# A change to a kernel

A Trainium2 kernel in Tile for eight cores. Each change is traced through the code before it is run; then its result is given, and at the end why.

## The inputs

From the reference program:

~~~python
kernel_name = 'mk_seq_postln_d1_jaxref_r4_360aa1'
_drawn_inputs = setup_float32
def setup_float32(seed: int=0):
    np.random.seed(seed)
    _w = jnp.asarray
    def _L0_attn_setup():
        import math
        import jax, jax.numpy as jnp
        import numpy as np
        EPS_SUM = 1e-07
        EPS_NORM = 1e-12
        def _l2norm(x, axis):
            n = jnp.sqrt(jnp.sum(x * x, axis=axis, keepdims=True))
            return x / jnp.maximum(n, EPS_NORM)
        key = jax.random.key(0)
        ks = jax.random.split(key, 5)
        b, N, C = (4, 1024, 256)
        x = jax.random.normal(ks[0], (b, N, C), dtype=jnp.float32)
        Wqkv = jax.random.normal(ks[1], (C, 3 * C), dtype=jnp.float32) / math.sqrt(C)
        bqkv = jax.random.normal(ks[2], (3 * C,), dtype=jnp.float32) * 0.01
        Wln = jax.random.normal(ks[3], (C, C), dtype=jnp.float32) / math.sqrt(C)
        bln = jax.random.normal(ks[4], (C,), dtype=jnp.float32) * 0.01
        return {'x': x, 'Wqkv': Wqkv, 'bqkv': bqkv, 'Wln': Wln, 'bln': bln}
    _L0_attn_in = _L0_attn_setup()
    def _L0_ffn_setup():
        import jax, jax.numpy as jnp
        import numpy as np
        B, S, D = (4, 1024, 256)
        E, H = (16, 128)
        key = jax.random.key(0)
        k0, k1, k2, k3 = jax.random.split(key, 4)
        std = 1.0 / np.sqrt(D)
        input_tensor = jax.random.normal(k0, (B, S, D), dtype=jnp.float32)
        expert_sel = jax.random.normal(k1, (E, D), dtype=jnp.float32) * std
        keys = jax.random.normal(k2, (E, D, H), dtype=jnp.float32) * std
        values = jax.random.normal(k3, (E, H, D), dtype=jnp.float32) * (1.0 / np.sqrt(E * H))
        return {'input_tensor': input_tensor, 'expert_sel': expert_sel, 'keys': keys, 'values': values}
    _L0_ffn_in = _L0_ffn_setup()
    _d = {'L0_attn_x': _L0_attn_in['x'], 'L0_attn_Wqkv': _L0_attn_in['Wqkv'], 'L0_attn_bqkv': _L0_attn_in['bqkv'], 'L0_attn_Wln': _L0_attn_in['Wln'], 'L0_attn_bln': _L0_attn_in['bln'], 'L0_ffn_expert_sel': _L0_ffn_in['expert_sel'], 'L0_ffn_keys': _L0_ffn_in['keys'], 'L0_ffn_values': _L0_ffn_in['values']}
    _x0 = _d['L0_attn_x']
    _d['L0_attn_x'] = jax.random.normal(jax.random.fold_in(jax.random.key(0), 1), (8, 1024, 256), dtype=_x0.dtype)
    del _x0
    return _d
def setup_float32(seed=0):
    import zlib
    import numpy as np
    out = dict(_drawn_inputs(seed))
    spreads = {}
    factors = {'L0_attn_bln': 8.0}
    for name, (base, spread) in spreads.items():
        noise = np.random.default_rng([zlib.crc32(name.encode()), seed]).standard_normal(out[name].shape)
        drawn = base * np.exp(spread * noise) if base else spread * noise
        out[name] = jnp.asarray(drawn.astype(out[name].dtype))
    for name, factor in factors.items():
        out[name] = (out[name] * factor).astype(out[name].dtype)
    return out
def setup_inputs():
    return {k: jnp.asarray(v).astype(jnp.bfloat16) for k, v in setup_float32(0).items()}
~~~

## The kernel

This version passes the check below. Lines that stand in the diff are not repeated here, as marked.

~~~python
import concourse.bass as bass
import concourse.tile as tile
from concourse import mybir
from concourse.libnrt import PhysicalAddress, logical_to_physical_core_id
from concourse.replica_groups import get_dma_mask_from_physical
P = 128
N = 1024
# ... lines 8 to 14 stand in the diff
ALU = mybir.AluOpType
def input_shard_spec():
    return {"L0_attn_x": (("core_a", "core_b", "hbm"), None, None)}
def _phys(arm, rank):
    base = arm.logical - arm.logical % 8
    return logical_to_physical_core_id(base + rank, arm.node_id_4, trn_type="TRN2")
def kernel(tc, ins, outs):
    nc = tc.nc
    x = ins["L0_attn_x"]
    wqkv = ins["L0_attn_Wqkv"]
    bqkv = ins["L0_attn_bqkv"]
    wln = ins["L0_attn_Wln"]
    bln = ins["L0_attn_bln"]
    esel = ins["L0_ffn_expert_sel"]
    keys = ins["L0_ffn_keys"]
    values = ins["L0_ffn_values"]
# ... lines 31 to 142 stand in the diff
            nc.scalar.activation(out=k2[:], in_=ps[:], func=ACT.Square, accum_out=s[:])
            b = wk.tile([P, 1], FP, name="kb")
            nc.vector.tensor_scalar(out=b[:], in0=s[:], scalar1=1e-7, scalar2=None, op0=ALU.add)
# ... lines 146 to 310 stand in the diff
~~~

## The check

Each version is built for the chip and then run in the instruction-level simulator with its race detector on. The run must end, and the outputs must be finite and agree with the reference within bounds. A version can fail by a data race, a semaphore race, a deadlock, NaN or inf, wrong values, a read of memory that it has not written, or a refusal by the build. The simulator fills memory that was never written with NaN and refuses most reads of bytes that still belong to an earlier tile. Tile gives a tile its slot at its first write; tiles of one tag take their slots in the order in which the code first writes them, while other ready work may be reordered; a deadlock over slots is found when the kernel is built. The race detector takes semaphore waits and drains, with what follows from them, as order. Queue order serves between TensorE's matmuls and transposes, except in the row-tile case below; on another engine it does not order a compute instruction's write after an earlier compute instruction's read, whatever the distance. It also counts as data races, when nothing orders them, two engines on one PSUM bank and 32-partition quadrant, reads included; two matmuls from different row tiles of one tiling mode into one bank and quadrant; and two Pool instructions in which different Q7 cores both read or both write the same 16 partitions, the cores being counted from each operand's start partition. A wait on an engine's compute instruction covers its earlier compute instructions. Most reads of SBUF or PSUM bytes last written under another tensor's name are refused, padding included.

## Change 1, to the kernel above

~~~diff
--- before.py
+++ after.py
@@ -8,7 +8,8 @@
 C = 256
 T = N // P
 E = 16
-NPIECE = 4
+G = 4
+PIECES = ((0, 2), (2, 2), (4, 2), (6, 1), (7, 1))
 BF = mybir.dt.bfloat16
 FP = mybir.dt.float32
 ACT = mybir.ActivationFunctionType
@@ -31,112 +32,103 @@
     out = outs[0]
     with (
         tc.sbuf_pool(name="cst", bufs=1) as cst,
-        tc.sbuf_pool(name="wk", bufs=3) as wk,
+        tc.sbuf_pool(name="wk", bufs=8) as wk,
         tc.psum_pool(name="pb", bufs=4) as pb,
         tc.tile_pool(name="dr", bufs=1, space=bass.MemoryType.DRAM) as dr,
     ):
-        x_sb = cst.tile([P, T, C], BF, name="x_sb")
-        w_sb = cst.tile([P, 2, 768], BF, name="w_sb")
+        x_sb = [cst.tile([P, 2, C], BF, name=f"x_sb{g}") for g in range(G)]
+        wq_sb = cst.tile([P, 2, C], BF, name="wq_sb")
+        wk_sb = cst.tile([P, 2, C], BF, name="wk_sb")
+        wv_sb = cst.tile([P, 2, C], BF, name="wv_sb")
         wln_sb = cst.tile([P, 2, C], BF, name="wln_sb")
-        brow = cst.tile([P, 768], BF, name="brow")
+        brow = cst.tile([P, 512], BF, name="brow")
         browc = cst.tile([P, 512], BF, name="browc")
         bvcol = cst.tile([P, 2], BF, name="bvcol")
         blnb = cst.tile([P, C], BF, name="blnb")
         es_sb = cst.tile([P, C], BF, name="es_sb")
-        keys_sb = cst.tile([P, E, 2, P], BF, name="keys_sb")
-        val_sb = cst.tile([P, E, C], BF, name="val_sb")
-        nc.vector.memset(browc[:], 0.0)
+        keys_sb = [cst.tile([P, 4, 2, P], BF, name=f"keys_sb{j}") for j in range(4)]
+        val_sb = [cst.tile([P, 4, C], BF, name=f"val_sb{j}") for j in range(4)]
+        xd = x[0].rearrange("(p t) c -> p t c", t=T)
+        wd = wqkv[:, :].rearrange("(p k) n -> p k n", k=2)
+        kd = keys[:, :, :].rearrange("e (p k) h -> p e k h", k=2)
+        vd = values[:, :, :].rearrange("e h d -> h e d")
         nc.vector.memset(es_sb[:], 0.0)
-        xv_ = x[0].rearrange("(p t) c -> p t c", t=T)
-        for j in range(2):
-            nc.sync.dma_start(out=x_sb[:, 4 * j:4 * j + 4, :], in_=xv_[:, 4 * j:4 * j + 4, :])
-        nc.scalar.dma_start(out=w_sb[:], in_=wqkv[:, :].rearrange("(p k) n -> p k n", k=2))
-        nc.scalar.dma_start(out=wln_sb[:], in_=wln[:, :].rearrange("(p k) n -> p k n", k=2))
-        nc.sync.dma_start(out=brow[0:1, :], in_=bqkv[:].rearrange("(o n) -> o n", o=1))
-        nc.sync.dma_start(out=bvcol[:], in_=bqkv[512:768].rearrange("(p k) -> p k", k=2))
-        nc.sync.dma_start(out=blnb[:], in_=bln[:].rearrange("(o n) -> o n", o=1).to_broadcast([P, C]))
+        nc.scalar.dma_start(out=wk_sb[:], in_=wd[:, :, C:2 * C])
+        nc.sync.dma_start(out=x_sb[0][:], in_=xd[:, 0:2, :])
+        nc.sync.dma_start(out=x_sb[1][:], in_=xd[:, 2:4, :])
+        nc.scalar.dma_start(out=brow[0:1, :], in_=bqkv[0:512].rearrange("(o n) -> o n", o=1))
+        nc.gpsimd.dma_start(out=bvcol[:], in_=bqkv[512:768].rearrange("(p k) -> p k", k=2))
+        nc.gpsimd.dma_start(out=blnb[:], in_=bln[:].rearrange("(o n) -> o n", o=1).to_broadcast([P, C]))
+        nc.sync.dma_start(out=wv_sb[:], in_=wd[:, :, 2 * C:3 * C])
+        nc.sync.dma_start(out=wln_sb[:], in_=wln[:, :].rearrange("(p k) n -> p k n", k=2))
+        nc.sync.dma_start(out=x_sb[2][:], in_=xd[:, 4:6, :])
+        nc.sync.dma_start(out=x_sb[3][:], in_=xd[:, 6:8, :])
+        nc.sync.dma_start(out=wq_sb[:], in_=wd[:, :, 0:C])
         nc.sync.dma_start(out=es_sb[0:E, :], in_=esel[:, :])
-        kv_ = keys[:, :, :].rearrange("e (p k) h -> p e k h", k=2)
-        vv_ = values[:, :, :].rearrange("e h d -> h e d")
         for j in range(4):
-            nc.sync.dma_start(out=keys_sb[:, 4 * j:4 * j + 4], in_=kv_[:, 4 * j:4 * j + 4])
+            nc.sync.dma_start(out=keys_sb[j][:], in_=kd[:, 4 * j:4 * j + 4])
         for j in range(4):
-            nc.sync.dma_start(out=val_sb[:, 4 * j:4 * j + 4], in_=vv_[:, 4 * j:4 * j + 4])
+            nc.sync.dma_start(out=val_sb[j][:], in_=vd[:, 4 * j:4 * j + 4])
         ident = cst.tile([P, P], BF, name="ident")
         nc.gpsimd.memset(ident[:], 0.0)
         nc.gpsimd.affine_select(out=ident[:], in_=ident[:], compare_op=ALU.not_equal, fill=1.0,
                                 base=0, pattern=[[-1, P]], channel_multiplier=1)
+        row0 = cst.tile([P, P], BF, name="row0")
+        nc.vector.memset(browc[:], 0.0)
+        nc.vector.memset(row0[:], 0.0)
+        nc.vector.memset(row0[0:1, :], 1.0)
         ones = cst.tile([P, 1], BF, name="ones")
-        nc.gpsimd.memset(ones[:], 1.0)
-        row0 = cst.tile([P, P], BF, name="row0")
-        nc.gpsimd.memset(row0[:], 0.0)
-        nc.gpsimd.memset(row0[0:1, :], 1.0)
+        nc.vector.memset(ones[:], 1.0)
         eps5 = cst.tile([P, 1], FP, name="eps5")
-        nc.gpsimd.memset(eps5[:], 1e-5)
-        mhalf = cst.tile([P, 1], FP, name="mhalf")
-        nc.gpsimd.memset(mhalf[:], -0.5)
-        wsum = cst.tile([P, 2, 2], FP, name="wsum")
-        wqk = cst.tile([P, 2, 512], BF, name="wqk")
-        nc.vector.reduce_sum(out=wsum[:], in_=w_sb[:, :, 0:512].rearrange("p k (g c) -> p k g c", g=2),
-                             axis=mybir.AxisListType.X)
-        nc.vector.tensor_scalar(out=wsum[:], in0=wsum[:], scalar1=1.0 / C, scalar2=None, op0=ALU.mult)
-        for k in range(2):
-            for g in range(2):
-                nc.vector.tensor_scalar(out=wqk[:, k, g * C:(g + 1) * C], in0=w_sb[:, k, g * C:(g + 1) * C],
-                                        scalar1=wsum[:, k, g:g + 1], scalar2=None, op0=ALU.subtract)
-        bsum = cst.tile([1, 2], FP, name="bsum")
-        nc.vector.reduce_sum(out=bsum[:], in_=brow[0:1, 0:512].rearrange("p (g c) -> p g c", g=2),
-                             axis=mybir.AxisListType.X)
-        nc.vector.tensor_scalar(out=bsum[:], in0=bsum[:], scalar1=1.0 / C, scalar2=None, op0=ALU.mult)
-        for g in range(2):
-            nc.vector.tensor_scalar(out=browc[0:1, g * C:(g + 1) * C], in0=brow[0:1, g * C:(g + 1) * C],
-                                    scalar1=bsum[:, g:g + 1], scalar2=None, op0=ALU.subtract)
-        bvrep = cst.tile([P, 2, P], BF, name="bvrep")
-        nc.vector.tensor_copy(out=bvrep[:], in_=bvcol[:].unsqueeze(2).to_broadcast([P, 2, P]))
-        xb = cst.tile([P, T, C], FP, name="xb")
-        for t in range(T):
-            nc.gpsimd.tensor_tensor(out=xb[:, t, :], in0=x_sb[:, t, :], in1=blnb[:], op=ALU.add)
-        xT = cst.tile([P, 2, N], BF, name="xT")
-        for g in range(2):
+        nc.vector.memset(eps5[:], 1e-5)
+        mhalf = cst.tile([P, 2], FP, name="mhalf")
+        nc.vector.memset(mhalf[:], -0.5)
+        selp = [cst.tile([P, P], BF, name=f"selp{g}") for g in range(G)]
+        for g in range(G):
+            nc.gpsimd.memset(selp[g][:], 0.0)
+        dum = cst.tile([P, 2], FP, name="dum")
+        nc.scalar.activation(out=dum[:, 0:1], in_=eps5[:], func=ACT.Sqrt)
+        junk = cst.tile([P, C], BF, name="junk")
+        def center(dst, src, name, on_act):
+            sm = cst.tile([P, 2], FP, name=f"{name}_sum")
+            if on_act:
+                for k in range(2):
+                    nc.scalar.activation(out=junk[:], in_=src[:, k, :], func=ACT.Identity, accum_out=sm[:, k:k + 1])
+            else:
+                nc.vector.reduce_sum(out=sm[:], in_=src[:], axis=mybir.AxisListType.X)
+            nc.vector.tensor_scalar(out=sm[:], in0=sm[:], scalar1=1.0 / C, scalar2=None, op0=ALU.mult)
+            for k in range(2):
+                nc.vector.tensor_scalar(out=dst[:, k, :], in0=src[:, k, :], scalar1=sm[:, k:k + 1], scalar2=None,
+                                        op0=ALU.subtract)
+        def center_row(g):
+            sl = slice(g * C, (g + 1) * C)
+            sm = cst.tile([1, 1], FP, name=f"brow_sum{g}")
+            nc.vector.reduce_sum(out=sm[:], in_=brow[0:1, sl], axis=mybir.AxisListType.X)
+            nc.vector.tensor_scalar(out=sm[:], in0=sm[:], scalar1=1.0 / C, scalar2=None, op0=ALU.mult)
+            nc.vector.tensor_scalar(out=browc[0:1, sl], in0=brow[0:1, sl], scalar1=sm[:], scalar2=None,
+                                    op0=ALU.subtract)
+        wkc = cst.tile([P, 2, C], BF, name="wkc")
+        wqc = cst.tile([P, 2, C], BF, name="wqc")
+        xT = [cst.tile([P, 2, 512], BF, name=f"xT{h}") for h in range(2)]
+        def xtrans(h):
             ps = pb.tile([P, 2, 512], BF, name="psT", tag="tr", bufs=2)
             for tt in range(4):
                 for k in range(2):
-                    nc.tensor.transpose(ps[:, k, tt * P:(tt + 1) * P], x_sb[:, 4 * g + tt, k::2], ident[:])
-            nc.vector.tensor_copy(out=xT[:, :, g * 512:(g + 1) * 512], in_=ps[:])
-        psb = pb.tile([P, 2], FP, name="psb", tag="big", bufs=4)
-        for cb in range(2):
-            nc.tensor.matmul(psb[:, cb:cb + 1], browc[:, cb * P:(cb + 1) * P], row0[:, 0:1],
-                             start=True, stop=True)
-        bq = cst.tile([P, 2], FP, name="bq")
-        nc.vector.tensor_copy(out=bq[:], in_=psb[:])
-        pst = pb.tile([P, 2, C], BF, name="pst", tag="tr", bufs=2)
-        for kj in range(2):
-            for ki in range(2):
-                nc.tensor.transpose(pst[:, kj, ki * P:(ki + 1) * P], w_sb[:, ki, 512 + kj:768:2], ident[:])
-        wvT = cst.tile([P, 2, C], BF, name="wvT")
-        nc.vector.tensor_copy(out=wvT[:], in_=pst[:])
-        wvp = cst.tile([P, 2, C], BF, name="wvp")
-        for ki in range(2):
-            psw = pb.tile([P, C], FP, name="psw", tag="big", bufs=4)
-            for kj in range(2):
-                nc.tensor.matmul(psw[:], wvT[:, kj, ki * P:(ki + 1) * P], wln_sb[:, kj, :],
-                                 start=kj == 0, stop=kj == 1)
-            nc.vector.tensor_copy(out=wvp[:, ki, :], in_=psw[:])
-        bvb = cst.tile([P, C], FP, name="bvb")
-        psv = pb.tile([P, C], FP, name="psv", tag="big", bufs=4)
-        for kj in range(2):
-            nc.tensor.matmul(psv[:], bvrep[:, kj, :], wln_sb[:, kj, :], start=kj == 0, stop=kj == 1)
-        nc.vector.tensor_copy(out=bvb[:], in_=psv[:])
+                    nc.tensor.transpose(ps[:, k, tt * P:(tt + 1) * P], x_sb[2 * h + tt // 2][:, tt % 2, k::2],
+                                        ident[:])
+            nc.vector.tensor_copy(out=xT[h][:, 0, :], in_=ps[:, 0, :])
+            nc.scalar.copy(out=xT[h][:, 1, :], in_=ps[:, 1, :])
         k2n = cst.tile([P, T, C], BF, name="k2n")
         k4n = cst.tile([P, T, C], BF, name="k4n")
         vb = cst.tile([P, T, C], BF, name="vb")
+        xb = cst.tile([P, T, C], FP, name="xb")
         xv = cst.tile([P, T, C], FP, name="xv")
-        pskv = [pb.tile([P, C], FP, name=f"pskv{i}", tag=f"acc{i}", bufs=1) for i in range(2)]
-        psks = pb.tile([P, 2], FP, name="psks", tag="tr", bufs=2)
+        def xt(t, k):
+            return xT[t // 4][:, k, (t % 4) * P:(t % 4 + 1) * P]
         def kstage(t):
             ps = pb.tile([P, C], FP, name="psk", tag="big", bufs=4)
             for k in range(2):
-                nc.tensor.matmul(ps[:], xT[:, k, t * P:(t + 1) * P], wqk[:, k, C:2 * C], start=k == 0, stop=False)
+                nc.tensor.matmul(ps[:], xt(t, k), wkc[:, k, :], start=k == 0, stop=False)
             nc.tensor.matmul(ps[:], row0[:], browc[:, C:2 * C], start=False, stop=True)
             k2 = wk.tile([P, C], BF, name="k2")
             s = wk.tile([P, 1], FP, name="ks")
@@ -146,165 +138,291 @@
             nc.vector.reciprocal(out=b[:], in_=b[:])
             nc.vector.tensor_scalar(out=k2n[:, t, :], in0=k2[:], scalar1=b[:], scalar2=None, op0=ALU.mult)
             nc.scalar.activation(out=k4n[:, t, :], in_=k2n[:, t, :], func=ACT.Square)
+        bvb = cst.tile([P, C], FP, name="bvb")
+        wvp = cst.tile([P, 2, C], BF, name="wvp")
         def vstage(t):
             ps = pb.tile([P, C], FP, name="psvv", tag="big", bufs=4)
             for k in range(2):
-                nc.tensor.matmul(ps[:], xT[:, k, t * P:(t + 1) * P], wvp[:, k, :], start=k == 0, stop=k == 1)
+                nc.tensor.matmul(ps[:], xt(t, k), wvp[:, k, :], start=k == 0, stop=k == 1)
             nc.vector.tensor_tensor(out=vb[:, t, :], in0=ps[:], in1=bvb[:], op=ALU.add)
             nc.gpsimd.tensor_tensor(out=xv[:, t, :], in0=vb[:, t, :], in1=xb[:, t, :], op=ALU.add)
+        def xbstage(t):
+            nc.gpsimd.tensor_tensor(out=xb[:, t, :], in0=x_sb[t // 2][:, t % 2, :], in1=blnb[:], op=ALU.add)
+        center(wkc, wk_sb, "wk", True)
+        xtrans(0)
+        center_row(1)
+        kstage(0)
+        kstage(1)
+        pst = pb.tile([P, 2, C], BF, name="pst", tag="tr", bufs=2)
+        for kj in range(2):
+            for ki in range(2):
+                nc.tensor.transpose(pst[:, kj, ki * P:(ki + 1) * P], wv_sb[:, ki, kj::2], ident[:])
+        wvT = cst.tile([P, 2, C], BF, name="wvT")
+        nc.vector.tensor_copy(out=wvT[:], in_=pst[:])
+        kstage(2)
+        kstage(3)
+        for ki in range(2):
+            psw = pb.tile([P, C], FP, name="psw", tag="big", bufs=4)
+            for kj in range(2):
+                nc.tensor.matmul(psw[:], wvT[:, kj, ki * P:(ki + 1) * P], wln_sb[:, kj, :],
+                                 start=kj == 0, stop=kj == 1)
+            nc.vector.tensor_copy(out=wvp[:, ki, :], in_=psw[:])
+        bvrep = cst.tile([P, 2, P], BF, name="bvrep")
+        nc.gpsimd.tensor_copy(out=bvrep[:], in_=bvcol[:].unsqueeze(2).to_broadcast([P, 2, P]))
+        psv = pb.tile([P, C], FP, name="psv", tag="big", bufs=4)
+        for kj in range(2):
+            nc.tensor.matmul(psv[:], bvrep[:, kj, :], wln_sb[:, kj, :], start=kj == 0, stop=kj == 1)
+        nc.vector.tensor_copy(out=bvb[:], in_=psv[:])
+        for t in range(T):
+            xbstage(t)
+        xtrans(1)
+        center(wqc, wq_sb, "wq", False)
+        center_row(0)
+        psb = pb.tile([P, 2], FP, name="psb", tag="big", bufs=4)
+        for cb in range(2):
+            nc.tensor.matmul(psb[:, cb:cb + 1], browc[:, cb * P:(cb + 1) * P], row0[:, 0:1],
+                             start=True, stop=True)
+        bq = cst.tile([P, 2], FP, name="bq")
+        nc.vector.tensor_copy(out=bq[:], in_=psb[:])
+        pskv = [pb.tile([P, C], FP, name=f"pskv{i}", tag=f"acc{i}", bufs=1) for i in range(2)]
+        psks = pb.tile([P, 2], FP, name="psks", tag="tr", bufs=2)
         def kvstage(t):
             for cb in range(2):
                 nc.tensor.matmul(pskv[cb][:], k2n[:, t, cb * P:(cb + 1) * P], vb[:, t, :],
                                  start=t == 0, stop=t == T - 1)
+        def ksstage(t):
             for cb in range(2):
                 nc.tensor.matmul(psks[:, cb:cb + 1], k4n[:, t, cb * P:(cb + 1) * P], ones[:],
                                  start=t == 0 and cb == 0, stop=t == T - 1 and cb == 1, skip_group_check=True)
-        for t in range(T):
-            kstage(t)
-            vstage(t)
-            if t >= 2:
-                kvstage(t - 2)
-        q2T = cst.tile([P, 2, N], BF, name="q2T")
-        q4T = cst.tile([P, 2, N], BF, name="q4T")
-        def qstage(h):
-            for cb in range(2):
-                ps = pb.tile([P, 512], FP, name="psq", tag="big", bufs=4)
-                for k in range(2):
-                    nc.tensor.matmul(ps[:], wqk[:, k, cb * P:(cb + 1) * P], xT[:, k, h * 512:(h + 1) * 512],
-                                     start=k == 0, stop=k == 1)
-                nc.scalar.activation(out=q2T[:, cb, h * 512:(h + 1) * 512], in_=ps[:], func=ACT.Square,
-                                     bias=bq[:, cb:cb + 1])
-            sl = slice(h * 512, (h + 1) * 512)
-            nc.vector.tensor_tensor(out=q4T[:, :, sl], in0=q2T[:, :, sl], in1=q2T[:, :, sl], op=ALU.mult)
+        q2T = [cst.tile([P, 2, 512], BF, name=f"q2T{h}") for h in range(2)]
+        q4T = [cst.tile([P, 2, 512], BF, name=f"q4T{h}") for h in range(2)]
+        def qstage(h, cb):
+            ps = pb.tile([P, 512], FP, name="psq", tag="big", bufs=4)
+            for k in range(2):
+                nc.tensor.matmul(ps[:], wqc[:, k, cb * P:(cb + 1) * P], xT[h][:, k, :], start=k == 0, stop=k == 1)
+            nc.scalar.activation(out=q2T[h][:, cb, :], in_=ps[:], func=ACT.Square, bias=bq[:, cb:cb + 1])
+            nc.vector.tensor_tensor(out=q4T[h][:, cb, :], in0=q2T[h][:, cb, :], in1=q2T[h][:, cb, :], op=ALU.mult)
         alpha = cst.tile([P, T], FP, name="alpha")
         def astage(h):
             ps = pb.tile([P, 4], FP, name="ps4", tag="tr", bufs=2)
             for tt in range(4):
-                t = 4 * h + tt
                 for cb in range(2):
-                    nc.tensor.matmul(ps[:, tt:tt + 1], q4T[:, cb, t * P:(t + 1) * P], ones[:],
+                    nc.tensor.matmul(ps[:, tt:tt + 1], q4T[h][:, cb, tt * P:(tt + 1) * P], ones[:],
                                      start=cb == 0, stop=cb == 1)
             a = alpha[:, 4 * h:4 * h + 4]
             nc.scalar.activation(out=a, in_=ps[:], func=ACT.Sqrt)
             nc.vector.tensor_scalar(out=a, in0=a, scalar1=1e-19, scalar2=None, op0=ALU.max)
             nc.vector.reciprocal(out=a, in_=a)
-        qstage(0)
-        kvstage(T - 2)
-        kvstage(T - 1)
+        vstage(0)
+        kstage(4)
+        kvstage(0)
+        ksstage(0)
+        vstage(1)
+        kstage(5)
+        kvstage(1)
+        ksstage(1)
+        vstage(2)
+        kstage(6)
+        kvstage(2)
+        ksstage(2)
+        vstage(3)
+        kstage(7)
+        kvstage(3)
+        ksstage(3)
+        qstage(0, 0)
+        vstage(4)
+        ksstage(4)
+        ksstage(5)
+        kvstage(4)
+        qstage(0, 1)
+        vstage(5)
+        ksstage(6)
+        ksstage(7)
         gam = cst.tile([P, 2], FP, name="gam")
         nc.scalar.activation(out=gam[:], in_=psks[:], func=ACT.Sqrt)
         nc.vector.tensor_scalar(out=gam[:], in0=gam[:], scalar1=1e-12, scalar2=32.0, op0=ALU.max, op1=ALU.mult)
         nc.vector.reciprocal(out=gam[:], in_=gam[:])
+        kvstage(5)
+        vstage(6)
+        kvstage(6)
+        vstage(7)
+        qstage(1, 0)
+        kvstage(7)
+        astage(0)
         kvs = cst.tile([P, 2, C], BF, name="kvs")
-        for cb in range(2):
-            nc.scalar.activation(out=kvs[:, cb, :], in_=pskv[cb][:], func=ACT.Identity, scale=gam[:, cb:cb + 1])
-        astage(0)
-        qstage(1)
-        x1 = cst.tile([P, T, C], BF, name="x1")
-        x1T = cst.tile([P, 2, N], BF, name="x1T")
-        def ln1(t):
-            ps = pb.tile([P, C], FP, name="pst2", tag="big", bufs=4)
-            for cb in range(2):
-                nc.tensor.matmul(ps[:], q2T[:, cb, t * P:(t + 1) * P], kvs[:, cb, :], start=cb == 0, stop=cb == 1)
-            r = wk.tile([P, C], FP, name="r")
-            nc.vector.scalar_tensor_tensor(out=r[:], in0=ps[:], scalar=alpha[:, t:t + 1], in1=xv[:, t, :],
+        nc.scalar.activation(out=kvs[:, 0, :], in_=pskv[0][:], func=ACT.Identity, scale=gam[:, 0:1])
+        nc.vector.tensor_scalar(out=kvs[:, 1, :], in0=pskv[1][:], scalar1=gam[:, 1:2], scalar2=None, op0=ALU.mult)
+        qstage(1, 1)
+        r16 = cst.tile([P, T, C], BF, name="r16")
+        rs = cst.tile([P, T], FP, name="rs")
+        rT = [cst.tile([P, 2, 2 * P], BF, name=f"rT{g}") for g in range(G)]
+        def t2stage(g):
+            ps = pb.tile([P, 2, C], FP, name="pst2", tag="big", bufs=4)
+            for i in range(2):
+                t = 2 * g + i
+                for cb in range(2):
+                    nc.tensor.matmul(ps[:, i, :], q2T[t // 4][:, cb, (t % 4) * P:(t % 4 + 1) * P], kvs[:, cb, :],
+                                     start=cb == 0, stop=cb == 1)
+            for i in range(2):
+                t = 2 * g + i
+                r = wk.tile([P, C], FP, name="r")
+                m = wk.tile([P, 1], FP, name="m")
+                nc.vector.scalar_tensor_tensor(out=r[:], in0=ps[:, i, :], scalar=alpha[:, t:t + 1],
+                                               in1=xv[:, t, :], op0=ALU.mult, op1=ALU.add, accum_out=m[:])
+                nc.vector.tensor_scalar(out=m[:], in0=m[:], scalar1=-1.0 / C, scalar2=None, op0=ALU.mult)
+                if i == 0:
+                    nc.vector.tensor_scalar(out=r16[:, t, :], in0=r[:], scalar1=m[:], scalar2=None, op0=ALU.add)
+                else:
+                    nc.scalar.activation(out=r16[:, t, :], in_=r[:], func=ACT.Identity, bias=m[:])
+        def rtrans(g):
+            ps = pb.tile([P, 2, 2 * P], BF, name="psT2", tag="tr", bufs=2)
+            for i in range(2):
+                for k in range(2):
+                    nc.tensor.transpose(ps[:, k, i * P:(i + 1) * P], r16[:, 2 * g + i, k::2], ident[:])
+            nc.vector.tensor_copy(out=rT[g][:], in_=ps[:])
+        def rstat(g):
+            mv = wk.tile([P, 2, 2], FP, name="mv")
+            for i in range(2):
+                st = wk.tile([P, 6], FP, name="st")
+                nc.vector.bn_stats(out=st[:], in_=r16[:, 2 * g + i, :])
+                nc.vector.bn_aggr(out=mv[:, i, :], in_=st[:])
+            a = rs[:, 2 * g:2 * g + 2]
+            nc.vector.tensor_scalar(out=a, in0=mv[:, :, 1], scalar1=1e-5, scalar2=None, op0=ALU.add)
+            nc.gpsimd.tensor_tensor(out=a, in0=a, in1=mhalf[:], op=ALU.pow)
+        esT = cst.tile([P, 2, P], BF, name="esT")
+        def esstage():
+            pse = pb.tile([P, 2, P], BF, name="pse", tag="tr", bufs=2)
+            for k in range(2):
+                nc.tensor.transpose(pse[:, k, :], es_sb[:, k::2], ident[:])
+            nc.vector.tensor_copy(out=esT[:], in_=pse[:])
+        seld = [dr.tile([E, 2, P], BF, name=f"seld{g}") for g in range(G)]
+        selB = [cst.tile([P, E, 2 * P], BF, name=f"selB{g}") for g in range(G)]
+        def selstage(g):
+            ps = pb.tile([P, 2, E], FP, name="psl", tag="tr", bufs=2)
+            for i in range(2):
+                for k in range(2):
+                    nc.tensor.matmul(ps[:, i, :], rT[g][:, k, i * P:(i + 1) * P], esT[:, k, 0:E],
+                                     start=k == 0, stop=k == 1)
+            sg = wk.tile([P, 2, E], FP, name="sg")
+            for i in range(2):
+                t = 2 * g + i
+                nc.scalar.activation(out=sg[:, i, :], in_=ps[:, i, :], func=ACT.Sigmoid, scale=rs[:, t:t + 1])
+            for i in range(2):
+                t = 2 * g + i
+                nc.vector.tensor_scalar(out=selp[g][:, i * E:(i + 1) * E], in0=sg[:, i, :], scalar1=rs[:, t:t + 1],
+                                        scalar2=None, op0=ALU.mult)
+            psx = pb.tile([P, P], BF, name="psx", tag="tr", bufs=2)
+            nc.tensor.transpose(psx[:], selp[g][:], ident[:])
+            selT = wk.tile([2 * E, P], BF, name="selT")
+            nc.vector.tensor_copy(out=selT[:], in_=psx[0:2 * E, :])
+            for i in range(2):
+                nc.sync.dma_start(out=seld[g][:, i, :], in_=selT[i * E:(i + 1) * E, :])
+            for j in range(4):
+                src = seld[g][4 * j:4 * j + 4].rearrange("(o e) i n -> o e (i n)", o=1)
+                nc.sync.dma_start(out=selB[g][:, 4 * j:4 * j + 4, :], in_=src.to_broadcast([P, 4, 2 * P]))
+        hs = [cst.tile([P, E, 2 * P], BF, name=f"hs{g}") for g in range(G)]
+        def ffn1(g, j):
+            ps = pb.tile([P, 2, 2 * P], FP, name="psf", tag="big", bufs=4)
+            for i in range(2):
+                e = 2 * j + i
+                for k in range(2):
+                    nc.tensor.matmul(ps[:, i, :], keys_sb[e // 4][:, e % 4, k, :], rT[g][:, k, :],
+                                     start=k == 0, stop=k == 1)
+            sl = slice(2 * j, 2 * j + 2)
+            nc.scalar.activation(out=hs[g][:, sl, :], in_=ps[:], func=ACT.Relu)
+        def gate(g, j):
+            sl = slice(2 * j, 2 * j + 2)
+            nc.vector.tensor_tensor(out=hs[g][:, sl, :], in0=hs[g][:, sl, :], in1=selB[g][:, sl, :], op=ALU.mult)
+        o_sb = [cst.tile([P, n, C], BF, name=f"o{p}") for p, (_, n) in enumerate(PIECES)]
+        def ffn2mm(ps, t, e):
+            g, i = divmod(t, 2)
+            nc.tensor.matmul(ps[:], hs[g][:, e, i * P:(i + 1) * P], val_sb[e // 4][:, e % 4, :],
+                             start=e == 0, stop=e == E - 1)
+        def ln2(ps, t):
+            p = min(t // 2, 3) if t < 7 else 4
+            y = wk.tile([P, C], FP, name="y", bufs=4)
+            nc.vector.scalar_tensor_tensor(out=y[:], in0=r16[:, t, :], scalar=rs[:, t:t + 1], in1=ps[:],
                                            op0=ALU.mult, op1=ALU.add)
-            st = wk.tile([P, 6], FP, name="st")
-            mv = wk.tile([P, 2], FP, name="mv")
-            nc.vector.bn_stats(out=st[:], in_=r[:])
+            st = wk.tile([P, 6], FP, name="st2")
+            mv = wk.tile([P, 2], FP, name="mv2")
+            nc.vector.bn_stats(out=st[:], in_=y[:])
             nc.vector.bn_aggr(out=mv[:], in_=st[:])
-            rs = wk.tile([P, 1], FP, name="rs")
-            nc.gpsimd.tensor_tensor(out=rs[:], in0=mv[:, 1:2], in1=eps5[:], op=ALU.add)
-            nc.gpsimd.tensor_tensor(out=rs[:], in0=rs[:], in1=mhalf[:], op=ALU.pow)
-            nc.vector.tensor_scalar(out=x1[:, t, :], in0=r[:], scalar1=mv[:, 0:1], scalar2=rs[:],
-                                    op0=ALU.subtract, op1=ALU.mult)
-        def x1t(h):
-            ps = pb.tile([P, 2, 512], BF, name="psT2", tag="tr", bufs=2)
-            for tt in range(4):
-                for k in range(2):
-                    nc.tensor.transpose(ps[:, k, tt * P:(tt + 1) * P], x1[:, 4 * h + tt, k::2], ident[:])
-            nc.scalar.copy(out=x1T[:, :, h * 512:(h + 1) * 512], in_=ps[:])
-        pse = pb.tile([P, 2, P], BF, name="pse", tag="tr", bufs=2)
-        for k in range(2):
-            nc.tensor.transpose(pse[:, k, :], es_sb[:, k::2], ident[:])
-        esT = cst.tile([P, 2, P], BF, name="esT")
-        nc.vector.tensor_copy(out=esT[:], in_=pse[:])
-        seld = [dr.tile([E, 512], BF, name=f"seld{h}") for h in range(2)]
-        selB = [cst.tile([P, E, 512], BF, name=f"selB{h}") for h in range(2)]
-        def selstage(h):
-            ps = pb.tile([P, 512], FP, name="psl", tag="tr", bufs=2)
-            for k in range(2):
-                nc.tensor.matmul(ps[:], esT[:, k, :], x1T[:, k, h * 512:(h + 1) * 512], start=k == 0, stop=k == 1)
-            sel = wk.tile([E, 512], BF, name="sel")
-            nc.scalar.activation(out=sel[:], in_=ps[0:E, :], func=ACT.Sigmoid)
-            nc.sync.dma_start(out=seld[h][:], in_=sel[:])
-            for j in range(4):
-                src = seld[h][4 * j:4 * j + 4, :].rearrange("(o e) n -> o e n", o=1).to_broadcast([P, 4, 512])
-                nc.sync.dma_start(out=selB[h][:, 4 * j:4 * j + 4, :], in_=src)
-        hs = [cst.tile([P, E, 512], BF, name=f"hs{h}") for h in range(2)]
-        def ffn1(h, e):
-            ps = pb.tile([P, 512], FP, name="psf", tag="big", bufs=4)
-            for k in range(2):
-                nc.tensor.matmul(ps[:], keys_sb[:, e, k, :], x1T[:, k, h * 512:(h + 1) * 512],
-                                 start=k == 0, stop=k == 1)
-            hr = wk.tile([P, 512], BF, name="hr", bufs=12)
-            nc.scalar.activation(out=hr[:], in_=ps[:], func=ACT.Relu)
-            nc.vector.tensor_tensor(out=hs[h][:, e, :], in0=hr[:], in1=selB[h][:, e, :], op=ALU.mult)
-        o_sb = [cst.tile([P, 2, C], BF, name=f"o{p}") for p in range(NPIECE)]
-        def ffn2(h, tt):
-            t = 4 * h + tt
-            ps = pb.tile([P, C], FP, name="pso", tag=f"acc{tt % 2}", bufs=1)
-            for e in range(E):
-                nc.tensor.matmul(ps[:], hs[h][:, e, tt * P:(tt + 1) * P], val_sb[:, e, :],
-                                 start=e == 0, stop=e == E - 1)
-            r = wk.tile([P, C], FP, name="r")
-            nc.vector.tensor_tensor(out=r[:], in0=ps[:], in1=x1[:, t, :], op=ALU.add)
-            st = wk.tile([P, 6], FP, name="st")
-            mv = wk.tile([P, 2], FP, name="mv")
-            nc.vector.bn_stats(out=st[:], in_=r[:])
-            nc.vector.bn_aggr(out=mv[:], in_=st[:])
-            rs = wk.tile([P, 1], FP, name="rs")
-            nc.scalar.activation(out=rs[:], in_=mv[:, 1:2], func=ACT.Sqrt, bias=eps5[:])
-            nc.vector.reciprocal(out=rs[:], in_=rs[:])
-            nc.vector.tensor_scalar(out=o_sb[t // 2][:, t % 2, :], in0=r[:], scalar1=mv[:, 0:1], scalar2=rs[:],
-                                    op0=ALU.subtract, op1=ALU.mult)
-        for t in range(4):
-            ln1(t)
-        x1t(0)
+            sd = wk.tile([P, 1], FP, name="sd")
+            nc.scalar.activation(out=sd[:], in_=mv[:, 1:2], func=ACT.Sqrt, bias=eps5[:])
+            nc.vector.reciprocal(out=sd[:], in_=sd[:])
+            nc.vector.tensor_scalar(out=o_sb[p][:, t - PIECES[p][0], :], in0=y[:], scalar1=mv[:, 0:1],
+                                    scalar2=sd[:], op0=ALU.subtract, op1=ALU.mult)
+        def acc(t):
+            return pb.tile([P, C], FP, name="pso", tag=f"acc{t % 2}", bufs=1)
+        def both(g1, g2):
+            for i in range(2):
+                ps = acc(i)
+                for j in range(4):
+                    ffn1(g1, 4 * i + j)
+                    gate(g1, 4 * i + j)
+                    for e in range(4 * j, 4 * j + 4):
+                        ffn2mm(ps, 2 * g2 + i, e)
+                ln2(ps, 2 * g2 + i)
+        def only2(g2):
+            for i in range(2):
+                ps = acc(i)
+                for e in range(E):
+                    ffn2mm(ps, 2 * g2 + i, e)
+                ln2(ps, 2 * g2 + i)
+        t2stage(0)
+        t2stage(1)
+        rtrans(0)
+        astage(1)
+        nc.scalar.activation(out=dum[:, 1:2], in_=eps5[:], func=ACT.Sigmoid)
+        esstage()
+        rstat(0)
+        t2stage(2)
+        for j in range(2):
+            ffn1(0, j)
+        rtrans(1)
         selstage(0)
-        astage(1)
-        for t in range(4, 8):
-            ln1(t)
-        for e in range(E):
-            ffn1(0, e)
-        x1t(1)
+        rstat(1)
+        t2stage(3)
+        for j in range(2, 5):
+            ffn1(0, j)
         selstage(1)
-        for tt in range(4):
-            for e in range(4 * tt, 4 * tt + 4):
-                ffn1(1, e)
-            ffn2(0, tt)
-        for tt in range(4):
-            ffn2(1, tt)
-        recv = [cst.tile([P, 7, 2 * C], BF, name=f"recv{p}") for p in range(NPIECE)]
+        rtrans(2)
+        rstat(2)
+        for j in range(5, 8):
+            ffn1(0, j)
+        rtrans(3)
+        selstage(2)
+        rstat(3)
+        for j in range(8):
+            ffn1(1, j)
+            gate(0, j)
+        selstage(3)
+        for j in range(8):
+            gate(1, j)
+        both(2, 0)
+        only2(1)
+        both(3, 2)
+        only2(3)
+        recv = [cst.tile([P, 7, n * C], BF, name=f"recv{p}") for p, (_, n) in enumerate(PIECES)]
         ov = out[:, :, :].rearrange("r (p t) c -> p r t c", t=T)
         with tc.collective(replica_groups=[list(range(8))], shared_outs=[r[:] for r in recv],
-                           sems=NPIECE) as cc:
+                           sems=len(PIECES)) as cc:
             for arm in tc.SwitchCoreId([mybir.EngineType.Pool, mybir.EngineType.SP]):
                 rank = arm.logical % 8
                 if rank == 0:
                     me = arm.pa.phys
                     inc = sum(bin(get_dma_mask_from_physical(_phys(arm, r), me)).count("1") for r in range(1, 8))
                     cc.wait_entry_barrier(synchronizes=[r[:] for r in recv])
-                    for p in range(NPIECE):
-                        nc.sync.dma_start(out=ov[:, 0, 2 * p:2 * p + 2, :], in_=o_sb[p][:])
+                    for p, (t0, n) in enumerate(PIECES):
+                        nc.sync.dma_start(out=ov[:, 0, t0:t0 + n, :], in_=o_sb[p][:])
                         cc.wait_inc(cc.sems[p], inc, acquire=[recv[p][:]])
-                        nc.sync.dma_start(out=ov[:, 1:8, 2 * p:2 * p + 2, :].rearrange("p r t c -> p r (t c)"),
+                        nc.sync.dma_start(out=ov[:, 1:8, t0:t0 + n, :].rearrange("p r t c -> p r (t c)"),
                                           in_=recv[p][:])
                 else:
                     dst = _phys(arm, 0)
                     pa = PhysicalAddress.from_phys(dst, node_id=arm.node_id_4)
                     mask = get_dma_mask_from_physical(arm.pa.phys, dst)
-                    for p in range(NPIECE):
+                    for p in range(len(PIECES)):
                         cc.remote_dma(recv[p][:, rank - 1, :], o_sb[p][:].rearrange("p t c -> p (t c)"),
                                       remote_sem=cc.sems[p], pid=pa.pnc, routing_id=pa.rid,
                                       dma_engine_mask=mask)
~~~

### Trace

1. The hunks in order.
- Constants: `NPIECE` becomes `G = 4` and five `PIECES`.
- Pools: `wk` goes from 3 to 8 buffers. `x_sb`, `keys_sb`, `val_sb` and the Wqkv tile are split. DMAs are reordered, two of them moved to `nc.gpsimd`.
- Constants move to VectorE; `selp`, `dum`, `junk`, `center`, `center_row` and `xtrans` are new. `bsum` and `wsum` become per-part sums.
- k, v and q stages keep their tags `tr`, `big`, `acc0`, `acc1` in a new order. `ksstage` is split off; `q2T`, `q4T` are per half.
- LN1 becomes a centred `r16` plus a deferred `rs`. The FFN runs in four groups of two tiles, with `selB`, `hs`, `rT`, `seld` per group and the gate in place.
- The tail uses five `recv` tiles and `sems=len(PIECES)`.

2. Space, in bytes per partition. Inputs and weights: x 4096, four weights 4096, brow and browc 2048, blnb and es 1024, keys and values 16384, ident and row0 512, selp 1024, junk 512, wkc and wqc 2048 give 31744. Then xT 4096, k2n/k4n/vb 12288, xb/xv 16384, bvb/wvp/wvT/bvrep 3584, q2T/q4T 8192, kvs 1024, r16 4096, rT 4096, esT 512 reach 86016. selB and hs add 65536, o 4096, recv 28672: 184320. In `wk`: k2 4096, r 8192, sg 1024, selT 2048, y 4096 make 203776. Eight tiny tags at 8 × 32 bytes and the tiny constants add about 2.6 KiB, so about 206400. The Trainium skill's SBUF page leaves about 208 KiB, 212992 bytes. It fits, with over 6 KB left.

3. PSUM space: 2 + 4 + 1 + 1 = 8 slots. The largest tiles are `psT` (2×512×2 = 2048), `pst2` and `psf` (2×256×4 = 2048), one bank each.

4. Are all bytes written before they are read? `brow` is loaded on row 0 only, and `center_row` reads `brow[0:1, sl]` with g = 0, 1 inside 512 columns. `browc` is zeroed, then row 0 is filled. `selp[g]` is zeroed whole, then columns 0..31 are written, and the full 128 columns are transposed. Only `psx[0:2 * E, :]` is read. `es_sb` is zeroed before its 16 rows arrive. `mhalf` is `[P, 2]` and fully set. `dum` and `junk` are never read.

5. Indices. Tile t of x lies in `x_sb[t // 2][:, t % 2]`. `xtrans(1)`, tt = 3, takes `x_sb[3][:, 1]`, which is t = 7. `xt(7, k)` reads `xT[1]` columns 384..511. Every channel split by k is c = 2p + k: `k::2` in transposes, `(p k)` in wd, keys and wln. For `wvT`, the stationary slice `kj, ki*P` matches as c = 2p + ki.

6. Could two accumulation groups in one bank harm each other? In `t2stage`, i = 0 runs cb 0, 1, and then i = 1 starts. Its `start` clears bits, not data, so the finished columns survive. But `kvs[:, 0]` comes from ScalarE and `kvs[:, 1]` from VectorE: could i = 1, cb = 0 slip ahead of i = 0, cb = 1? Tile's bank tracker gives same-bank pairs of one tensor queue order between TensorE instructions, so the code order holds. The same answers `astage`, where `q4T` is now written per cb. `psks` has one start at t = 0, cb = 0; column 1 finds clear bits and overwrites, and `ksstage` runs 0..7 in order.

7. Two engines on one bank: `xtrans` lets VectorE read `ps[:, 0, :]` and ScalarE `ps[:, 1, :]` of a single bank, which the PSUM page counts as a collision when simultaneous. Tile serialises same-bank pairs of different engines within a tensor, so a wait stands between them. The two kvs reads use different tiles, `pskv[0]` and `pskv[1]`.

8. Slots. First writes on `tr`: psT(0), pst, psT(1), psks, ps4(0), psT2(0), ps4(1), pse, psT2(1), psl(0), psx(0), psl(1), psx(1), and so on. psks is held from `ksstage(0)` to `gam`; the next new tile, ps4(0), is written after `gam` in code, and nothing before `gam` needs another slot. psx needs sg from psl, two slots suffice. On `big`, `t2stage(2)` needs alpha columns 4, 5 from `astage(1)`, which stands earlier and depends on `qstage(1, *)`, also earlier. acc0 and acc1 pass from pskv to pso after the kvs reads. Each tile's last reader stands in the code before the first write that needs its slot, so no cycle.

9. Group loops. `ffn1(0, j)` covers 0..1, 2..4, 5..7. `gate(0, j)` and `gate(1, j)` cover 0..7. `both(2, 0)` runs i = 0 with j 0..3 and i = 1 with 4..7, gating all of hs[2], while e runs 0..15 for t = 0 and again for t = 1. `only2(1)` handles t = 2, 3; `both(3, 2)` handles 4, 5 and finishes hs[3]; `only2(3)` handles 6, 7. Each gate reads a `selB[g]` filled by `selstage(g)` earlier. Row i*16 + e of selT goes to `seld[g][e, i]`, and `(i n)` gives column i*128 + n, matching rT and hs.

10. Algebra. With r16 = r − mean and rs = (var + 1e-5)^−0.5, x1 = r16·rs. The selector uses `scale=rs` per token. rs is positive, so relu(x1·k) = rs·relu(r16·k), and `selp` = sg·rs supplies the factor. y = r16·rs + ffn. `rstat` adds 1e-5 on VectorE, then raises to −0.5. This agrees with the old form up to bf16 rounding.

11. Is `accum_out=m[:]` on `scalar_tensor_tensor` the row sum? The Trainium skill does not say how this op folds its accumulator. A sum of results is needed, since m is then scaled by −1/C. op1 is add, and m is fp32. The printed lines give no contrary evidence, so a residual doubt stays here. Its operands are legal: one PSUM tensor, one SBUF tensor, a `[P, 1]` scalar.

12. GpSimd touches only SBUF: pow on rs, the bvrep copy, xb, xv, memsets, all starting at partition 0, so no two Q7 cores meet on the same 16 partitions. `selT[16:32]` is read by DMA, which needs no quadrant start.

13. Tail. t = 6 maps to piece 3, index 0; t = 7 to piece 4, index 0; t = 5 to piece 2, index 1. recv widths n*C match `o_sb[p]` flattened and the `(t c)` view. Each semaphore p receives one remote DMA per sender with its mask bits, and rank 0 waits on that same sum `inc`. Five semaphores, five waits, five recv tiles in `synchronizes`.

14. Weighing: no certain fault was found. The riskiest new access is the shared bank in `t2stage` with kvs halves from two engines, closed by same-bank queue order on TensorE. The accumulator of step 11 and the SBUF total are the remaining doubts. The forecast is that the version should pass.

Verdict before the run: it passes the check (chance of passing: 83 in 100).

### Result

The version passed the check.

## Why change 1 passed

A near version read memory that it had not written, or went out of bounds:

~~~text
concourse.bass_interp.WorkerFailure: Worker process crashed during simulation: 1 (exit code 1), 2 (exit code 1), 3 (exit code 1), 4 (exit code 1), 5 (exit code 1), 6 (exit code 1), 7 (exit code 1), 8 (exit code 1)
Worker 1 raised RuntimeError: Attempt to read data for sbuf tensor selB0_485 (id: 94) accessed memory that's uninitialized
(The other workers' errors are in this exception's `raised`, and on stderr.)
~~~

From that version to this one:

~~~diff
--- before.py
+++ after.py
@@ -53,4 +53,5 @@
         kd = keys[:, :, :].rearrange("e (p k) h -> p e k h", k=2)
         vd = values[:, :, :].rearrange("e h d -> h e d")
+        nc.vector.memset(es_sb[:], 0.0)
         nc.scalar.dma_start(out=wk_sb[:], in_=wd[:, :, C:2 * C])
         nc.sync.dma_start(out=x_sb[0][:], in_=xd[:, 0:2, :])
@@ -79,5 +80,4 @@
         ones = cst.tile([P, 1], BF, name="ones")
         nc.vector.memset(ones[:], 1.0)
-        nc.vector.memset(es_sb[:], 0.0)
         eps5 = cst.tile([P, 1], FP, name="eps5")
         nc.vector.memset(eps5[:], 1e-5)
@@ -331,4 +331,6 @@
             sl = slice(2 * j, 2 * j + 2)
             nc.scalar.activation(out=hs[g][:, sl, :], in_=ps[:], func=ACT.Relu)
+        def gate(g, j):
+            sl = slice(2 * j, 2 * j + 2)
             nc.vector.tensor_tensor(out=hs[g][:, sl, :], in0=hs[g][:, sl, :], in1=selB[g][:, sl, :], op=ALU.mult)
         o_sb = [cst.tile([P, n, C], BF, name=f"o{p}") for p, (_, n) in enumerate(PIECES)]
@@ -358,4 +360,5 @@
                 for j in range(4):
                     ffn1(g1, 4 * i + j)
+                    gate(g1, 4 * i + j)
                     for e in range(4 * j, 4 * j + 4):
                         ffn2mm(ps, 2 * g2 + i, e)
@@ -393,5 +396,8 @@
         for j in range(8):
             ffn1(1, j)
+            gate(0, j)
         selstage(3)
+        for j in range(8):
+            gate(1, j)
         both(2, 0)
         only2(1)
~~~

The near version broke at the gating of group 0. `ffn1(0, j)` runs for j = 0, 1 before `selstage(0)`, and only `selstage(0)` fills `selB[0]`, by `nc.sync.dma_start(out=selB[g][:, 4 * j:4 * j + 4, :], ...)`.

In the passing version `ffn1` ends at the Relu into `hs[g]`. The multiplication stands in `def gate(g, j):`. `gate(0, j)` and `gate(1, j)` are called after `selstage(0)` to `selstage(2)`. Those for groups 2 and 3 run inside `both(2, 0)` and `both(3, 2)`, after `selstage(3)`. So every read of `selB[g]` follows its writer in the code.

The near version lacked the `def gate` line, so the `nc.vector.tensor_tensor` belonged to `ffn1`. Its first call, `ffn1(0, 0)`, multiplied by `selB[0]` with no writer yet. The message names `selB0_485` as uninitialized.

The deciding rule comes from code and message: dependencies follow the order in which the code traces accesses, so a read traced before its only writer has nothing to wait for.

The `es_sb` memset moved ahead of its DMA concerns another hazard: a later memset would clear the 16 loaded rows. The message does not show it (not run alone).

On a chip. No chip run of this version is shown, and a pass in the simulator leaves that open.

The trace in hindsight. The forecast was right. Step 9 decided it: "Each gate reads a `selB[g]` filled by `selstage(g)` earlier" holds for all four groups. Step 4's "`es_sb` is zeroed before its 16 rows arrive" also closes the other moved line.

Step 14's "The riskiest new access is the shared bank in `t2stage`" is a ranking that no run here tests; the near run failed at another access, the `selB[0]` read that then stood in `ffn1`.

Step 13's "rank 0 waits on that same sum" is loose: `cc.wait_inc` only declares the count, and the later DMA reading `recv[p]` waits.

Step 2's "about 2.6 KiB" recounts to 2464 bytes, total 206240, leaving about 6,600. Step 3's list of the largest tiles omits `psq`, whose 512 FP32 columns are also 2048 bytes; it too fits one bank. Step 1's "Constants move to VectorE" is too wide, since `ident` stays on `nc.gpsimd`, and step 12's list omits its `affine_select`, which also touches only SBUF from partition 0.

The pass settles the space doubt, and in the simulator step 11's accumulator guess.

To carry over. When a reordering moves a helper's calls ahead of a producer stage, list every tensor that each call of the helper reads and check that this call stands after the call that fills each one. If one read comes too early, see whether it has been split off and called later.
